# A change to a kernel

A Trainium2 kernel in raw Bass. Each change is traced through the code before it is run; then its result is given, and at the end why.

## The inputs

From the reference program:

~~~python
kernel_name = 'mk_xattn_ffn_d1_seqx_r4_6fd75a'
~~~

The reference program's inputs, by name, type and shape:

~~~text
x: float32 [1, 2048, 256]
ctx_1024: float32 [1, 1601, 256]
mask_BxS2_bk0: bool [1, 1601]
L0_xattn_ln_x_g: float32 [256]
L0_xattn_ln_x_b: float32 [256]
L0_xattn_ln_l_g: float32 [256]
L0_xattn_ln_l_b: float32 [256]
L0_xattn_q_gamma: float32 [64]
L0_xattn_k_gamma: float32 [64]
L0_xattn_W_q: float32 [256, 256]
L0_xattn_W_kv: float32 [256, 512]
L0_xattn_W_out: float32 [256, 256]
L0_xattn_b_out: float32 [256]
L0_ffn_w1: float32 [1024, 256]
L0_ffn_conv_w: float32 [1024, 1, 3]
L0_ffn_conv_b: float32 [1024]
L0_ffn_w2: float32 [256, 1024]
~~~

## The kernel

This version passes the check below. Parts that the changes do not touch are left out, as marked.

~~~python
from contextlib import ExitStack
import numpy as np
import concourse.bass as bass
from concourse import mybir
ALU = mybir.AluOpType
ACT = mybir.ActivationFunctionType
AX = mybir.AxisListType
F32 = mybir.dt.float32
F16 = mybir.dt.float16
BF16 = mybir.dt.bfloat16
I32 = mybir.dt.int32
U8 = mybir.dt.uint8
P = 128
ROUND = 12582912.0
HALF_AT = 1536.0
# ... lines 16 to 18 left out
QUANT_EPS = 1e-5
# ... lines 20 to 23 left out
class Chain:
    def __init__(self, engine, sem, before=0, passed=None):
        self.engine, self.sem, self.before, self.n, self.passed = engine, sem, before, 0, passed
    def __call__(self, instruction):
        self.n += 1
        instruction.then_inc(self.sem, 1)
        self.engine.wait_ge(self.sem, self.before + self.n)
        if self.passed is not None:
            self.engine.sem_inc(self.passed, 1)
# ... lines 33 to 37 left out
):
    S, D = x.shape[1], x.shape[2]
# ... lines 40 to 43 left out
    HID = w1.shape[0]
    T = S // P
# ... lines 46 to 51 left out
    NT = 2 * (XP + CP)
    QUAD = 4
    HP = H // 2
    OW = DH + 1
    CHUNK = 4 * P
    NCH = S // CHUNK
    SUB = CHUNK // P
    VW = 2 * DH + 1
    BT = 2
    BC = BT * P
    NB = T // BT
    FB = 4 * P
    NF = S // FB
    FT = FB // P
# ... lines 66 to 70 left out
    with es:
        def sb(name, shape, dt):
            return es.enter_context(nc.sbuf_tensor(name, shape, dt))
        def sem(name):
            return es.enter_context(nc.semaphore(name))
# ... lines 76 to 78 left out
        by = es.enter_context(nc.psum_tensor("by", [P, 512], F32))
        bank = [sc[0][:, 0, :], sc[0][:, 1, :], sc[1][:, 0, :], sc[1][:, 1, :], heads[:, 0, :], heads[:, 1, :], bx[:, :], by[:, :]]
        xs = sb("xs", [P, NT, D], F32)
# ... lines 82 to 118 left out
        fst = sb("fst", [P, 4, 6], F32)
        fmv = sb("fmv", [P, 4, 2], F32)
        frs = sb("frs", [P, 2, 4], F32)
# ... lines 122 to 128 stand in the diff
            at[0] += words
            assert at[0] <= arena.shape[1]
            return arena[:, at[0] - words:at[0]]
# ... lines 132 to 150 left out
        y_late = [y, probf[:, 0:2 * D].rearrange("p (t d) -> p t d", t=2)]
# ... lines 152 to 166 left out
        uq = [qf[:, 2 * HID + n * HID // 2:2 * HID + (n + 1) * HID // 2].bitcast(F16) for n in range(2)]
        ores = [cbuf[:, (2 + n) * BT * D:(3 + n) * BT * D].rearrange("p (t d) -> p t d", t=BT) for n in range(2)]
        probh = arena[:, 0:QUAD * 2 * CHUNK].bitcast(BF16).rearrange("p (k e c two) -> p k e c two", k=QUAD, e=2, two=2)[:, :, :, :, 1]
        names = """w_norm w_rest w_proj mask_in w_ffn pairs_in ident_ready consts zero_ready count_step
            count_ready scale_ready limit_ready max_ps max_step max_taken qst_ready kq_ready shift_col shift_ps
            shift_ready kb_ready col_in stats_step rstd_step rstd_ready z_ready zt_ready
            lnt_ready kc_ready v_ps proj_ready raw_ready vhi_ready vlo_ready sq_ready ss_ready rms_ready qkn_ready
            qkt_ready kh_ready kl_ready qh_ready ql_ready wabs_ready wsum_ps wmean_step
# ... lines 175 to 181 stand in the diff
        scores_ready = [sem(f"scores_ready{j}") for j in range(QUAD)]
        exp_done = [sem(f"exp_done{j}") for j in range(QUAD)]
        rest_ready = [sem(f"rest_ready{j}") for j in range(QUAD)]
# ... lines 185 to 190 stand in the diff
        block = es.enter_context(nc.Block())
        pq = bank[0].rearrange("p (t g c) -> p t g c", t=2, g=HP)
        zt = bank[1].rearrange("p (k t c) -> p k t c", k=KD, t=2)
# ... lines 194 to 199 left out
        uqt = [t[:, 0:512].bitcast(F16) for t in ut]
# ... lines 201 to 204 left out
        def product_bank(n, t):
            return ob[t % 2 if n == NF - 1 else 0]
        row_banks = [(bx[:, :], by[:, :]), (bank[0], bank[1]), (bank[4], bank[5])]
# ... lines 208 to 217 stand in the diff
        def quads_of(engine):
            engine.wait_ge(s["count_ready"], 1)
            return engine.value_load(counti[64:65, 0:1], min_val=1, max_val=CP // 2) + XP // 2
# ... lines 221 to 247 left out
        def _(sp):
            sp.dma_start(xs[:, 0:2, :], xt[:, 0:2, :]).then_inc(d_x[0], 16)
            sp.dma_start(wqkv[:, :, 0:INNER], w_q.rearrange("(k p) n -> p k n", p=P)).then_inc(s["w_proj"], 16)
            sp.dma_start(wqkv[:, :, INNER:3 * INNER], w_kv.rearrange("(k p) n -> p k n", p=P)).then_inc(s["w_proj"], 16)
            for n in range(1, XP):
                sp.dma_start(xs[:, 2 * n:2 * n + 2, :], xt[:, 2 * n:2 * n + 2, :]).then_inc(d_x[n], 16)
# ... lines 254 to 261 left out
            sp.dma_start(xs[0:CREST, T + 2 * CFULL, :], crow[0:CREST, :]).then_inc(d_c[CFULL], 16)
# ... lines 263 to 270 left out
            for d in d_x + d_c:
                sp.wait_ge(d, 16)
                sp.sem_inc(s["pairs_in"], 1)
            nq = quads_of(sp)
            def stage_keys(g, n, i, first=False):
                for pr in range(2):
                    if not first:
                        wait(sp, scores_ready[2 * pr + 1], n)
                        sp.sem_inc(s["passed"], 1)
                    sp.dma_start(kst[:, pr, :, :, :], kk[:, g, bass.ds(i * QUAD + 2 * pr, 2), :, :]).then_inc(k_staged[pr], 16)
            def stage_queries(c, g):
                cols = bass.ds(c * CHUNK, CHUNK)
                sp.dma_start(qs[:, g, 0, :], qh[:, g, cols]).then_inc(q_staged[g], 16)
                sp.dma_start(qs[:, g, 1, :], ql[:, g, cols]).then_inc(q_staged[g], 16)
# ... lines 285 to 292 left out
            sp.sem_inc(s["passed"], 1)
# ... lines 294 to 298 left out
            sp.sem_inc(s["passed"], 1)
# ... lines 300 to 319 left out
            for n in range(NB - 1):
                sp.wait_ge(s["res_ready"], n * BT + BT)
                sp.dma_start(outt[:, n * BT:(n + 1) * BT, :], ores[n % 2]).then_inc(stored[n % 2], 16)
            for t in range(BT):
                sp.wait_ge(s["res_ready"], (NB - 1) * BT + t + 1)
                sp.dma_start(outt[:, (NB - 1) * BT + t:(NB - 1) * BT + t + 1, :], ores[1][:, t:t + 1, :]).then_inc(stored[1], 16)
            sp.wait_ge(stored[0], 16 * (NB // 2))
            sp.wait_ge(stored[1], 16 * (NB // 2 - 1 + BT))
        @block.gpsimd
        def _(pool):
# ... lines 330 to 332 left out
            g.affine_select(out=ident[:], in_=ident[:], compare_op=ALU.not_equal, fill=1.0, base=0,
# ... lines 334 to 336 left out
            g.memset(halves[:], -0.5).then_inc(s["consts"], 1)
            g.memset(ones[:], 1.0).then_inc(s["consts"], 1)
            g.memset(one16[:], 1.0).then_inc(s["consts"], 1)
# ... lines 340 to 346 stand in the diff
                pool.sem_inc(s["passed"], 1)
                if kind == "latent":
                    g.tensor_scalar(rs[:, 0, :], mv[:, :, 1], 1.0 + LN_EPS, LN_EPS * LN_EPS, ALU.mult, ALU.add).then_inc(s["rstd_step"], 1)
                else:
                    g.tensor_scalar(rs[:, 0, :], mv[:, :, 1], LN_EPS, None, ALU.add).then_inc(s["rstd_step"], 1)
                pool.wait_ge(s["rstd_step"], n + 1)
                pool.sem_inc(s["passed"], 1)
                g.tensor_tensor(rs[:, 1, :], rs[:, 0, :], halves[:, 0:2], ALU.pow).then_inc(s["rstd_ready"], 1)
            def heads_scale(n, g0):
# ... lines 356 to 358 left out
                g.tensor_tensor(f[2], f[0], halves[:, :].rearrange("p (t g) -> p t g", t=2)[:, :, g0:], ALU.pow).then_inc(s["rms_ready"], 1)
# ... lines 360 to 369 left out
            def prep_scale(b, cols=slice(0, 2)):
                pool.wait_ge(s["prep_step"], 4 * b + 4)
                pool.sem_inc(s["passed"], 1)
# ... lines 373 to 381 stand in the diff
                pool.wait_ge(s["w_rest"], 64)
                step = Chain(pool, s["bias_step"], 0)
                step(g.tensor_copy(bparts[:, 0, :], bout[:, 0, :]))
                step(g.tensor_tensor(bout[:, 1, :], bout[:, 0, :], bparts[:, 0, :], ALU.subtract))
                step(g.tensor_copy(bparts[:, 1, :], bout[:, 1, :]))
                step(g.tensor_tensor(bout[:, 0, :], bout[:, 1, :], bparts[:, 1, :], ALU.subtract))
                step(g.tensor_copy(bparts[:, 2, :], bout[:, 0, :]))
                for i in range(3):
                    last = g.tensor_scalar(bparts[:, i, :], bparts[:, i, :], ident[0:3, i:i + 1], None, ALU.mult)
                step(last)
                step(g.tensor_tensor(bparts[:, 0, :], bparts[:, 0, :], bparts[:, 1, :], ALU.add))
                step(g.tensor_tensor(bparts[:, 3, :], bparts[:, 0, :], bparts[:, 2, :], ALU.add))
# ... lines 394 to 408 left out
        def _(dve):
# ... lines 410 to 426 left out
            def key_bias():
                dve.wait_ge(s["col_in"], 16 * (CFULL + 1))
                e.tensor_scalar(kb[:, T:NT], mcol[:, :], -MASKED, MASKED + SHIFT, ALU.mult, ALU.add).then_inc(s["kb_ready"], 1)
            def gamma_product():
# ... lines 431 to 436 left out
                e.tensor_scalar(counti[64:65, 1:2], grow[64:65, DH:DH + 1], float(DH) ** 0.5, SAFE,
                                ALU.mult, ALU.is_gt).then_inc(s["limit_ready"], 1)
# ... lines 439 to 441 left out
            def stats(n):
# ... lines 443 to 448 left out
                dve.sem_inc(s["passed"], 1)
                for t in range(2):
                    e.bn_stats(st[:, t, :], token_tile(n, t)).then_inc(s["stats_step"], 1)
                for t in range(2):
                    dve.wait_ge(s["stats_step"], n * 4 + 2)
                    dve.sem_inc(s["passed"], 1)
# ... lines 455 to 462 left out
            def squares(n, g0):
# ... lines 464 to 466 left out
                e.tensor_scalar(ss[:, 0, :].rearrange("p (t g) -> p t g", t=2)[:, :, g0:],
                                ss[:, 1, :].rearrange("p (t g) -> p t g", t=2)[:, :, g0:],
                                1.0 / DH, RMS_EPS * RMS_EPS, ALU.mult, ALU.max).then_inc(s["ss_ready"], 1)
            def v_low(n):
                wait(dve, "vhi_ready", n + 1)
                slots = bass.ds(2 * n, 2)
                e.tensor_tensor(v[:, slots, :, DH + 1:VW], pv, v[:, slots, :, 0:DH], ALU.subtract).then_inc(s["vlo_ready"], 1)
# ... lines 474 to 481 left out
            def k_low(n):
                wait(dve, "kh_ready", n + 1)
                slots = kk[:, :, bass.ds(2 * n, 2), :, :]
                e.tensor_tensor(slots[:, :, :, 1, :], pk.rearrange("p t g c -> p g t c"), slots[:, :, :, 0, :], ALU.subtract).then_inc(s["kl_ready"], 1)
            def q_low(n):
                wait(dve, "qh_ready", n + 1)
                cols = bass.ds(n * 2 * P, 2 * P)
# ... lines 489 to 517 left out
            def last_keys(i):
# ... lines 519 to 522 left out
                dve.sem_inc(s["passed"], 1)
                e.tensor_copy(slots[:, :, :, 0, :], src).then_inc(s["kc_ready"], 1)
                dve.wait_ge(s["kc_ready"], i + 1)
                e.tensor_tensor(slots[:, :, :, 1, :], src, slots[:, :, :, 0, :], ALU.subtract).then_inc(s["kl_ready"], 1)
            def remainder(n, j):
                dve.wait_ge(exp_done[j], n + 1)
                e.scalar_tensor_tensor(out=rest[:, j, :, :], in0=prob[:, j, :, :], scalar=SHRINK, in1=probh[:, j, :, :],
                                       op0=ALU.mult, op1=ALU.subtract).then_inc(rest_ready[j], 1)
            normed_heads(nq * 2 - 2, H, 0)
            squares(nq * 2 - 1, H)
            with dve.If(unsafe(dve) > 0):
# ... lines 534 to 540 left out
                for hp in range(HP):
                    with dve.Fori(0, T) as t:
                        cols = bass.ds(t * P, P)
                        e.tensor_copy(qst[:, 0, :], qh[:, hp, cols])
                        e.tensor_copy(qst[:, 1, :], ql[:, hp, cols]).then_inc(s["qst_ready"], 1)
                        for eh in range(2):
# ... lines 547 to 551 left out
                                dve.sem_inc(s["passed"], 1)
# ... lines 553 to 562 left out
                            e.tensor_scalar(y[:, 0, 0:1], largest_score[:, 0:1], -1.0, MASKED,
                                            ALU.mult, ALU.max).then_inc(s["shift_col"], 1)
# ... lines 565 to 577 left out
            def weights_summed(n):
                dve.wait_ge(s["w_ffn"], 32)
                half = (w1raw, w2raw)[n // 2][:, n % 2 * (HID * D // P // 2):(n % 2 + 1) * (HID * D // P // 2)]
                e.tensor_reduce(wsum[:, n:n + 1], half, AX.X, ALU.add, apply_absolute_value=True).then_inc(s["wabs_ready"], 1)
# ... lines 582 to 585 left out
            def weights_mean():
# ... lines 587 to 590 left out
                e.reciprocal(wmean[:, 2:4], wmean[:, 0:2]).then_inc(s["wmean_ready"], 2)
# ... lines 592 to 597 left out
            def sums_inverted(v):
                dve.wait_ge(s["out_ready"], v + 1)
                e.reciprocal(rec[:, :, :], wide[:, :, :, DH]).then_inc(s["rec_step"], 1)
            def heads_weighed(v, c, hp):
                dst = att[:, bass.ds(c * SUB, SUB), hp * 2 * DH:(hp + 1) * 2 * DH].rearrange("p s (e d) -> p e s d", e=2)
                dve.wait_ge(s["rec_step"], v + 1)
                dve.sem_inc(s["passed"], 1)
                for eh in range(2):
                    last = e.tensor_tensor(dst[:, eh, :, :], wide[:, eh, :, 0:DH],
                                           rec[:, eh, :].rearrange("p (s a) -> p s a", a=1).to_broadcast([P, SUB, DH]), ALU.mult)
                last.then_inc(s["heads_done"], 1)
# ... lines 609 to 616 left out
            def tile_of(b, t):
                return xs[:, bass.ds(b * 2 + t, 1), :].rearrange("p a d -> p (a d)")
            def add_attention(b):
                dve.wait_ge(s["y_ps"], b + 1)
                e.tensor_tensor(pair_of_tiles(b), rows_bank(b)[1].rearrange("p (t d) -> p t d", t=2), pair_of_tiles(b), ALU.add).then_inc(s["x1_ready"], 1)
            def row_stats(b, c0=0):
                dve.wait_ge(s["x1_ready"], b + 1)
                dve.sem_inc(s["passed"], 1)
                for t in range(2):
                    e.bn_stats(fst[:, c0 + t, :], tile_of(b, t)).then_inc(s["prep_step"], 1)
            def row_moments(b, c0=0):
                dve.wait_ge(s["prep_step"], 4 * b + 2)
                dve.sem_inc(s["passed"], 1)
                for t in range(2):
                    e.bn_aggr(fmv[:, c0 + t, :], fst[:, c0 + t, :]).then_inc(s["prep_step"], 1)
            def row_normed(b):
                dve.wait_ge(s["rstd2_ready"], b + 1)
                dve.sem_inc(s["passed"], 1)
                for t in range(2):
                    last = e.tensor_scalar(y[:, t, :], tile_of(b, t), fmv[:, t, 0:1], frs[:, 1, t:t + 1], ALU.subtract, ALU.mult)
                last.then_inc(s["row_step"], 1)
            def row_largest(b):
                dve.wait_ge(s["row_step"], 7 * b + 1)
                e.tensor_reduce(fq[:, 0, 0:2], y, AX.X, ALU.max, apply_absolute_value=True).then_inc(s["row_step"], 1)
            def row_scale(b):
                dve.wait_ge(s["row_step"], 7 * b + 2)
                e.tensor_scalar(fq[:, 1, 0:2], fq[:, 0, 0:2], QUANT_EPS, 1.0 / 127.0, ALU.max, ALU.mult).then_inc(s["row_step"], 1)
            def row_inverse(b):
                dve.wait_ge(s["row_step"], 7 * b + 3)
                e.reciprocal(fq[:, 2, 0:2], fq[:, 1, 0:2]).then_inc(s["row_step"], 1)
            def row_rounded(b):
                dve.wait_ge(s["row_step"], 7 * b + 4)
                dve.sem_inc(s["passed"], 1)
                for t in range(2):
                    last = e.tensor_scalar(y[:, t, :], y[:, t, :], fq[:, 2, t:t + 1], ROUND, ALU.mult, ALU.add)
                last.then_inc(s["row_step"], 1)
            def row_scaled_back(b):
                dve.wait_ge(s["row_step"], 7 * b + 5)
                dve.sem_inc(s["passed"], 1)
                for t in range(2):
                    last = e.tensor_scalar(y[:, t, :], y[:, t, :], ROUND, fq[:, 1, t:t + 1], ALU.subtract, ALU.mult)
                last.then_inc(s["row_step"], 1)
            def row_high(b):
                dve.wait_ge(s["row_step"], 7 * b + 6)
                wait(dve, "xd_ps", b)
                e.tensor_copy(dq16[:, 0, :, :], y).then_inc(s["row_step"], 1)
            def row_low(b):
                dve.wait_ge(s["row_step"], 7 * b + 7)
                e.tensor_tensor(dq16[:, 1, :, :], y, dq16[:, 0, :, :], ALU.subtract).then_inc(s["dq_ready"], 1)
# ... lines 666 to 692 left out
            e.memset(xd[:, :, :, S + 1:S + 2], 0.0).then_inc(s["pad_done"], 1)
            with dve.Fori(0, NCH - 1) as c:
                for hp in range(HP):
                    b = c * HP + hp
                    first = nq * (b + HP)
# ... lines 698 to 702 left out
                    with dve.Fori(2, nq - 2) as i:
                        remainders(first + i)
                    remainder(first + nq - 2, 0)
                    row_normed(b)
                    remainder(first + nq - 2, 1)
                    row_largest(b)
                    row_scale(b)
                    remainder(first + nq - 2, 2)
                    row_inverse(b)
                    row_rounded(b)
                    remainder(first + nq - 2, 3)
                    row_scaled_back(b)
                    remainder(first + nq - 1, 0)
                    row_high(b)
# ... lines 717 to 724 stand in the diff
                    c = ct[n % 3][:, j, 1:FB]
                    e.scalar_tensor_tensor(out=c, in0=hb[(n * J + j) % 3][:, 0:FB - 1], scalar=cw[:, j, 0:1], in1=c,
                                           op0=ALU.mult, op1=ALU.add).then_inc(s["left_ready"], 1)
            def right_taps(n, k):
                for j in range(2 * k, 2 * k + 2):
                    dve.wait_ge(s["left_ready"], n * J + j + 1)
                    c = ct[n % 3][:, j, 0:FB - 1]
                    e.scalar_tensor_tensor(out=c, in0=hb[(n * J + j) % 3][:, 1:FB], scalar=cw[:, j, 2:3], in1=c,
                                           op0=ALU.mult, op1=ALU.add).then_inc(s["taps_done"], 1)
            def edge_products(n):
                dve.wait_ge(s["edge_ps"], n + 1)
                e.tensor_tensor(edges[:, :, :], edge_bank(n), cw[:, :, 0:3:2], ALU.mult).then_inc(s["edge_step"], 1)
            def edge_taps(n, k):
                js = slice(2 * k, 2 * k + 2)
                dve.wait_ge(s["edge_step"], n + 1)
                dve.wait_ge(s["taps_done"], n * J + 2 * k + 2)
                c = ct[n % 3][:, js, 0:FB:FB - 1]
                e.tensor_tensor(c, c, edges[:, js, :], ALU.add).then_inc(s["edge_done"], 1)
            def largest(n, t):
# ... lines 744 to 752 stand in the diff
                dve.wait_ge(s["scale_back"], m + 1)
                dve.wait_ge(s["o_ps"], m + 1)
# ... lines 755 to 774 stand in the diff
                e.tensor_scalar(fq[:, 1, 2 * i:2 * i + 2], fq[:, 0, 2 * i:2 * i + 2], QUANT_EPS, 1.0 / 127.0, ALU.max, ALU.mult).then_inc(late_step[i], 1)
            def late_inverted(i):
                dve.wait_ge(late_step[i], 3)
                e.reciprocal(fq[:, 2, 2 * i:2 * i + 2], fq[:, 1, 2 * i:2 * i + 2]).then_inc(late_inverse[i], 1)
            def late_scaled_back(i):
                dve.wait_ge(late_rounded[i], 1)
                for t in range(2):
                    c = 2 * i + t
                    last = e.tensor_scalar(y_late[i][:, t, :], y_late[i][:, t, :], ROUND, fq[:, 1, c:c + 1], ALU.subtract, ALU.mult)
                last.then_inc(late_step[i], 1)
            def late_high(i):
                dve.wait_ge(late_step[i], 4)
                e.tensor_copy(dq_late[i][:, 0, :, :], y_late[i]).then_inc(late_step[i], 1)
            def late_low(i):
# ... lines 789 to 794 stand in the diff
            right_taps(0, 1)
            add_attention(NB - 2)
            edge_taps(0, 0)
            edge_taps(0, 1)
# ... lines 799 to 816 stand in the diff
            edge_taps(0, 3)
            late_scaled_back(0)
            late_high(0)
# ... lines 820 to 823 left out
            for n in range(1, NF):
                for k in range(FT):
                    left_taps(n, k)
                    if k == 1:
# ... lines 828 to 846 stand in the diff
            a_ = nc.scalar
            with nc.allow_non_contiguous_dma(reason="a few hundred numbers, one per partition"):
                for i, (gain, bias) in enumerate(((ln_l_g, ln_l_b), (ln_x_g, ln_x_b))):
                    act.dma_start(lng[:, i, :, 0], gain.rearrange("(k p) -> p k", p=P)).then_inc(s["w_norm"], 16)
                    act.dma_start(lng[:, i, :, 1], bias.rearrange("(k p) -> p k", p=P)).then_inc(s["w_norm"], 16)
# ... lines 852 to 856 left out
            act.wait_ge(s["consts"], 1)
            a_.activation(largest_score[:, 0:1], halves[:, 0:1], ACT.Exp)
# ... lines 859 to 865 left out
            def gains(n, kind, par):
                wait(act, "zt_ready", n + 1)
                wait(act, "proj_ready", n - 1)
                for k in range(KD):
                    last = a_.activation(lnt[par][:, k, :, :], zt[:, k, :, :], ACT.Identity,
                                         scale=lng[:, kind, k, 0:1], bias=lng[:, kind, k, 1:2])
                last.then_inc(s["lnt_ready"], 1)
            def square(n, g0, par):
                wait(act, "raw_ready", n + 1)
                wait(act, "ss_ready", 2 * n)
                a_.activation(sq[:, :, g0:, :], raw[par][:, :, g0:, :], ACT.Square).then_inc(s["sq_ready"], 1)
            def k_high(n):
                wait(act, "qkt_ready", n + 1)
                a_.activation(kk[:, :, bass.ds(2 * n, 2), 0, :], pk.rearrange("p t g c -> p g t c"), ACT.Copy).then_inc(s["kh_ready"], 1)
            def v_high(n):
                wait(act, "v_ps", n + 1)
                a_.activation(v[:, bass.ds(2 * n, 2), :, 0:DH], pv, ACT.Copy).then_inc(s["vhi_ready"], 1)
            def q_high(n):
                cols = bass.ds(n * 2 * P, 2 * P)
                a_.activation(qh[:, :, cols].rearrange("p g (t c) -> p g t c", t=2), pq.rearrange("p t g c -> p g t c"),
                              ACT.Copy, scale=gq[:, 3:4]).then_inc(s["qh_ready"], 1)
# ... lines 887 to 907 left out
            def weights_rounded(w, half):
                src = (w1raw, w2raw)[w][:, half * (HID * D // P // 2):(half + 1) * (HID * D // P // 2)]
                act.wait_ge(s["wmean_ready"], 2)
                a_.activation(src, src, ACT.Identity, scale=wmean[:, 2 + w:3 + w], bias=shifts[:, 0:1]).then_inc(s["wround_ready"], 1)
            def weights_t(w, half):
                act.wait_ge(s["wt_ps"], w + 1)
                dst = w1t[:, half, :] if w == 0 else w2t[:, half * 4:(half + 1) * 4, :].rearrange("p j d -> p (j d)")
                a_.activation(dst, (bx if half == 0 else by)[:, :].bitcast(F16), ACT.Identity, bias=shifts[:, 1:2]).then_inc(s["wt_ready"], 1)
            def exponential(n, i, j):
                act.wait_ge(scores_ready[j], n + 1)
                act.sem_inc(s["passed"], 1)
                a_.activation(prob[:, j, :, :], sc[j % 2][:, :, :], ACT.Exp, bias=kb[:, bass.ds(i * QUAD + j, 1)]).then_inc(exp_done[j], 1)
# ... lines 920 to 922 left out
            def heads_t(b):
                act.wait_ge(s["ot_ps"], b + 1)
                a_.activation(ot.rearrange("p t k c -> p (t k c)"), rows_bank(b)[0], ACT.Copy).then_inc(s["ot_ready"], 1)
# ... lines 926 to 952 left out
            with act.Fori(0, NCH - 1) as c:
                for hp in range(HP):
                    b = c * HP + hp
                    first = nq * (b + HP)
# ... lines 957 to 964 left out
            def center(n, j):
                act.wait_ge(s["h_ps"], n * J + j + 1)
                if n > 2:
                    act.wait_ge(s["ut_ps"], (n - 2) * FT)
                a_.activation(ct[n % 3][:, j, :], hb[(n * J + j) % 3], ACT.Identity, scale=cw[:, j, 1:2],
                              bias=cb[:, j:j + 1]).then_inc(s["center_ready"], 1)
# ... lines 971 to 973 left out
            def silu(n, k):
                act.wait_ge(s["edge_done"], n * FT + k + 1)
                c = ct[n % 3][:, 2 * k:2 * k + 2, :]
                a_.activation(c, c, ACT.Silu).then_inc(s["u_ready"], 1)
            def quantize(n, t):
                m = n * FT + t
                act.wait_ge(s["uscale_ready"], m + 1)
                wait(act, "uqt_ps", m - 1)
                a_.activation(uf[t % 2], ut[turned(n, t)], ACT.Identity, scale=fu[:, 2, t:t + 1], bias=shifts[:, 0:1]).then_inc(s["uf_ready"], 1)
            def whole(n, t):
                m = n * FT + t
                act.wait_ge(s["uqt_ps"], m + 1)
                wait(act, "o_ps", m - 1)
                a_.activation(uq[t % 2], uqt[turned(n, t)], ACT.Identity, bias=shifts[:, 1:2]).then_inc(s["uq_ready"], 1)
            def late_heads_t(i):
# ... lines 989 to 994 stand in the diff
                    last = a_.activation(y_late[i][:, t, :], y_late[i][:, t, :], ACT.Identity, scale=fq[:, 2, 2 * i + t:2 * i + t + 1], bias=shifts[:, 2:3])
                last.then_inc(late_rounded[i], 1)
            center(0, 0)
            center(0, 1)
            late_heads_t(0)
            center(0, 2)
            center(0, 3)
# ... lines 1002 to 1012 stand in the diff
            silu(0, 3)
            center(1, 1)
            rows_t(NB - 2)
            center(1, 2)
            rows_t(NB - 1)
            for n in range(1, NF):
                center_ahead(n, 3)
                center_ahead(n, 4)
                quantize(n - 1, 0)
                whole(n - 1, 0)
                center_ahead(n, 5)
                center_ahead(n, 6)
                quantize(n - 1, 1)
                silu(n, 0)
                silu(n, 1)
                center_ahead(n, 7)
                whole(n - 1, 1)
# ... lines 1030 to 1054 stand in the diff
                wait(pe, "lnt_ready", n)
                for k in range(KD):
                    for t in range(2):
                        last = t_.transpose(zt[:, k, t, :], z[:, t, k * P:(k + 1) * P], ident[:, :])
# ... lines 1059 to 1099 left out
            def last_keys(i):
                n = nq * 2 - 2 + i
                pe.wait_ge(s["qkn_ready"], n + 1)
                pe.sem_inc(s["passed"], 1)
# ... lines 1104 to 1126 left out
            pe.sem_inc(s["passed"], 1)
            pe.wait_ge(s["raw_ready"], nq * 2)
            pe.sem_inc(s["passed"], 1)
            def all_operands():
                pe.wait_ge(s["kl_ready"], nq * 2)
                pe.sem_inc(s["passed"], 1)
                pe.wait_ge(s["vlo_ready"], nq * 2)
                pe.sem_inc(s["passed"], 1)
            vt = vs[:, :].rearrange("p (t n) -> p t n", n=VW)
            def largest_scores():
# ... lines 1137 to 1139 left out
                for hp in range(HP):
                    with pe.Fori(0, T) as t:
                        pe.wait_ge(s["qst_ready"], t + hp * T + 1)
                        pe.sem_inc(s["passed"], 1)
                        for eh in range(2):
                            m = (t + hp * T) * 2 + eh
                            rows = slice(eh * DH, (eh + 1) * DH)
                            with pe.Fori(0, nq) as i:
                                pe.wait_ge(s["kq_ready"], nq * m + i + 1)
                                pe.sem_inc(s["passed"], 1)
# ... lines 1150 to 1155 left out
            def score(c, hp, n, j, shifted, begins=False):
                if begins:
                    pe.wait_ge(q_staged[hp], c * 32 + 32)
                    pe.sem_inc(s["passed"], 1)
                if j % 2 == 0:
                    pe.wait_ge(k_staged[j // 2], n * 16 + 16)
                    pe.sem_inc(s["passed"], 1)
                wait(pe, exp_done[(j + 2) % QUAD], n + j // 2)
                pe.sem_inc(s["passed"], 1)
# ... lines 1165 to 1174 left out
            def values(hp, n, i, j, first, last_tile):
                pe.wait_ge(rest_ready[j], n + 1)
                for eh in range(2):
                    row = vt[:, bass.ds(i * (QUAD * H) + j * H + hp * 2 + eh, 1), :].rearrange("p a n -> p (a n)")
                    for sub in range(SUB):
                        hi = probh[:, j, eh, sub * P:(sub + 1) * P]
                        lo = rest[:, j, eh, sub * P:(sub + 1) * P]
                        o = heads[:, eh, sub * OW:(sub + 1) * OW]
                        t_.matmul(o, hi, row[:, 0:OW], start=first and sub == 0, stop=False, skip_group_check=True)
# ... lines 1184 to 1190 stand in the diff
                    wait(pe, "x1_ready", ahead)
                    bias_first(ahead)
                if first:
                    wait(pe, "heads_done", unit)
                if first and isinstance(unit, int) and unit == 0:
                    pe.wait_ge(s["kl_ready"], nq * 2 - 1)
                    pe.sem_inc(s["passed"], 1)
                    pe.wait_ge(s["vlo_ready"], nq * 2)
                    pe.sem_inc(s["passed"], 1)
                values(hp, n, i, 0, first, False)
                values(hp, n, i, 1, False, False)
                if between is not None:
                    between[0](between[1])
                c_, hp_ = (c, hp) if nxt in (None, ()) else nxt
# ... lines 1205 to 1210 stand in the diff
                pe.wait_ge(s["ost_ready"], b + 1)
                wait(pe, "xd_ready", b)
                for t in range(2):
# ... lines 1214 to 1224 left out
            def transpose_rows(b):
                pe.wait_ge(s["dq_ready"], b + 1)
                for t in range(2):
                    for k in range(KD):
                        for w in range(2):
# ... lines 1230 to 1235 stand in the diff
                if not shifted:
                    last_keys(0)
                for hp in range(HP):
                    base = nq * hp
                    quad(0, hp, hp, base, 0, True, None, shifted, (last_keys, 1) if hp == 0 and not shifted else None)
                    for i in range(1, 3 - hp):
                        quad(0, hp, hp, base + i, i, False, None, shifted)
                    with pe.Fori(3 - hp, nq - 1 - hp) as i:
                        quad(0, hp, hp, base + i, i, False, None, shifted)
                    if hp == 1:
                        transpose_weights(0)
                        quad(0, hp, hp, base + nq - 2, nq - 2, False, None, shifted)
                        transpose_weights(1)
                    quad(0, hp, hp, base + nq - 1, nq - 1, False, (0, 1) if hp == 0 else (1, 0), shifted).then_inc(s["out_ready"], 1)
# ... lines 1250 to 1252 left out
                def unit(cc, hp, nxt):
                    c = cc + 1
                    b = cc * HP + hp
                    base = nq * (b + HP)
                    quad(c, hp, b + HP, base, 0, True, None, shifted, ahead=b)
                    pe.wait_ge(s["wt_ready"], 4)
                    transpose_heads(b)
                    quad(c, hp, b + HP, base + 1, 1, False, None, shifted, (out_project, b))
# ... lines 1261 to 1267 stand in the diff
            def hidden(n, j):
                m = n * J + j
                pe.wait_ge(s["xd_ready"], min(NB - 2, 2 * n + 2) if n < NF - 1 else NB)
                wait(pe, "taps_done", m - 2)
                q = 0
                for k in range(KD):
                    for w in range(2):
                        last = t_.matmul(hb[m % 3], w1t[:, k, j * P:(j + 1) * P], xd[:, k, w, n * FB + 1:n * FB + 1 + FB],
                                         start=(q == 0), stop=(q == 3))
                        q += 1
                last.then_inc(s["h_ps"], 1)
# ... lines 1279 to 1281 left out
            def hidden_edges(n):
                pe.wait_ge(s["xd_ready"], min(NB, 2 * n + 3) if n else NB - 2)
                if n == 1:
                    pe.wait_ge(s["x1_ready"], NB)
                elif n > 1:
                    pe.wait_ge(s["uf_ready"], (n - 1) * FT)
# ... lines 1288 to 1295 left out
            def tokens_first(n, t):
                m = n * FT + t
                if m < 2:
                    pe.wait_ge(s["x1_ready"], NB - 1 + m)
                    pe.wait_ge(s["xd_ready"], NB - 1 + m)
# ... lines 1301 to 1307 stand in the diff
            def hidden_first(n, t):
                m = n * FT + t
                pe.wait_ge(s["uf_ready"], m + 1)
                for j in range(J):
                    last = t_.transpose(uqt[turned(n, t)][:, j * P:(j + 1) * P], uf[t % 2].bitcast(F16)[:, 2 * j * P:2 * (j + 1) * P:2], ident16[:, :])
# ... lines 1313 to 1319 stand in the diff
                for j in range(J):
                    last = t_.matmul(product_bank(n, t), uq[t % 2][:, j * P:(j + 1) * P], w2t[:, j, :], start=(j == 0), stop=(j == J - 1))
                last.then_inc(s["o_ps"], 1)
            def late_heads_first(i):
                b = NB - 2 + i
                pe.wait_ge(s["heads_done"], NCH * HP)
# ... lines 1326 to 1330 left out
            def late_project(i):
                b = NB - 2 + i
# ... lines 1333 to 1337 left out
            def late_rows_first(i):
                b = NB - 2 + i
# ... lines 1340 to 1343 left out
                            at_ = ((t * KD + k) * 2 + w) * P
                            last = t_.transpose(rows_bank(b)[0].bitcast(F16)[:, at_:at_ + P], dq_late[i][:, w, t, k * P:(k + 1) * P], ident16[:, :])
                last.then_inc(s["xd_ps"], 1)
# ... lines 1347 to 1354 stand in the diff
                late_heads_first(1)
                hidden(0, 3)
                late_project(0)
                hidden(0, 4)
                hidden(0, 5)
                late_project(1)
                hidden(0, 6)
                hidden(0, 7)
                hidden(1, 0)
# ... lines 1364 to 1371 left out
            hidden(1, 2)
# ... lines 1373 to 1375 left out
            for n in range(1, NF):
                for k in range(FT):
                    tokens_first(n - 1, k)
                    if k > 0:
                        hidden_first(n - 1, k - 1)
                    elif n > 1:
                        hidden_first(n - 2, FT - 1)
                    hidden_ahead(n, 2 * k + 3)
# ... lines 1384 to 1401 stand in the diff
            hidden_first(NF - 1, 3)
            second_product(NF - 1, 2)
            second_product(NF - 1, 3)
# ... lines 1405 to 1422 left out
~~~

## The check

Each version is built for the chip and then run in the instruction-level simulator with its race detector on. The run must end, and the outputs must be finite and agree with the reference within bounds. A version can fail by a data race, a semaphore race, a deadlock, NaN or inf, wrong values, a read of memory that it has not written, or a refusal by the build. The simulator fills memory that was never written with NaN and refuses most reads of bytes that still belong to an earlier tile.

## Change 1, to the kernel above

~~~diff
--- before.py
+++ after.py
@@ -122,7 +122,7 @@
         fq = sb("fq", [P, 3, 4], F32)
         fu = sb("fu", [P, 4, FT], F32)
         edges = sb("edges", [P, J, 2], F32)
-        shifts = sb("shifts", [P, 3], F32)
+        shifts = sb("shifts", [P, 4], F32)
         arena = sb("arena", [P, 11268], F32)
         at = [0]
         def view(words):
@@ -175,7 +175,7 @@
             wmean_ready wround_ready wq_ready wt_ps wt_ready out_ready rec_step
             heads_done ost_ready ot_ps ot_ready y_ps bias_step bias_ready x1_ready prep_step rstd2_step
             rstd2_ready dq_ready xd_ps xd_ready h_ps edge_ps center_ready left_ready taps_done edge_step edge_done
-            u_ready row_step ut_ps scale_step scale_back uscale_ready uf_ready uqt_ps uq_ready o_ps res_ready pad_done passed""".split()
+            u_ready row_step ut_ps scale_step scale_pool scale_back uscale_ready uf_ready uqt_ps uq_ready uq_late0 uq_late1 o_ps res_ready pad_done passed""".split()
         s = {n: sem(n) for n in names}
         d_x = [sem(f"x_in{i}") for i in range(XP)]
         d_c = [sem(f"c_in{i}") for i in range(CFULL + 1)]
@@ -185,6 +185,7 @@
         k_staged = [sem(f"k_staged{i}") for i in range(2)]
         q_staged = [sem(f"q_staged{i}") for i in range(HP)]
         late_step = [sem(f"late_step{i}") for i in range(2)]
+        late_normed = [sem(f"late_normed{i}") for i in range(2)]
         late_inverse = [sem(f"late_inverse{i}") for i in range(2)]
         late_rounded = [sem(f"late_rounded{i}") for i in range(2)]
         stored = [sem(f"stored{i}") for i in range(2)]
@@ -208,10 +209,20 @@
         def rows_bank(b):
             return row_banks[max(0, b - NB + 3) if isinstance(b, int) else 0]
         def turned(n, t):
-            return (n * FT + t) % 2 if n < NF - 1 else t % 3
+            return (n * FT + t) % 2 if n < NF - 1 else (2, 0, 1, 2)[t]
+        by_dve = [(NF - 2) * FT + 3, (NF - 1) * FT + 2]
+        def taken(m):
+            if m in by_dve:
+                return s[f"uq_late{by_dve.index(m)}"], 1
+            return s["uq_ready"], m + 1 - sum(k < m for k in by_dve)
         def turned_before(n, t):
             m = n * FT + t
-            return m - 2 if n < NF - 1 or t < 2 else m - 3
+            if n < NF - 1:
+                return m - 2
+            return (-1, m - 3, m - 3, m - 3)[t]
+        BY_POOL = (NF - 1) * FT - 1
+        def steps_before(m):
+            return m + max(0, m - BY_POOL)
         def wait(engine, name, value):
             if not isinstance(value, int) or value > 0:
                 engine.wait_ge(s[name] if isinstance(name, str) else name, value)
@@ -340,7 +351,8 @@
             g.memset(shifts[:, 0:1], ROUND_HALF).then_inc(s["consts"], 1)
             g.memset(shifts[:, 1:2], -HALF_AT).then_inc(s["consts"], 1)
             g.memset(shifts[:, 2:3], ROUND).then_inc(s["consts"], 1)
-            pool.wait_ge(s["consts"], 6)
+            g.memset(shifts[:, 3:4], -1.0).then_inc(s["consts"], 1)
+            pool.wait_ge(s["consts"], 7)
             def norm_scale(n, kind):
                 wait(pool, "stats_step", 4 * n + 4)
                 wait(pool, "z_ready", n)
@@ -373,9 +385,17 @@
                 step = Chain(pool, s["rstd2_step"], b, s["passed"])
                 step(g.tensor_scalar(frs[:, 0, cols], fmv[:, cols, 1], LN_EPS, None, ALU.add))
                 g.tensor_tensor(frs[:, 1, cols], frs[:, 0, cols], halves[:, 0:2], ALU.pow).then_inc(s["rstd2_ready"], 1)
+            def inverse_scale(m, t):
+                pool.wait_ge(s["scale_step"], steps_before(m) + 1)
+                g.tensor_scalar(fu[:, 1, t:t + 1], fu[:, 0, t:t + 1], QUANT_EPS, 1.0 / 127.0, ALU.max, ALU.mult).then_inc(s["scale_pool"], 1)
+                pool.wait_ge(s["scale_pool"], m + 1)
+                g.tensor_tensor(fu[:, 2, t:t + 1], fu[:, 1, t:t + 1], shifts[:, 3:4], ALU.pow).then_inc(s["uscale_ready"], 1)
             def scale_back(n, t):
                 m = n * FT + t
-                pool.wait_ge(s["scale_step"], 2 * m + 2)
+                if m < BY_POOL:
+                    inverse_scale(m, t)
+                else:
+                    pool.wait_ge(s["scale_step"], steps_before(m) + 2)
                 wait(pool, "res_ready", m - FT + 1)
                 g.tensor_tensor(fu[:, 3, t:t + 1], fu[:, 1, t:t + 1], wmean[:, 1:2], ALU.mult).then_inc(s["scale_back"], 1)
             def split_bias():
@@ -717,8 +737,6 @@
                     row_low(b)
                     for j in range(1, QUAD):
                         remainder(first + nq - 1, j)
-            sums_inverted(NCH * HP - 1)
-            heads_weighed(NCH * HP - 1, NCH - 1, HP - 1)
             def left_taps(n, k):
                 for j in range(2 * k, 2 * k + 2):
                     dve.wait_ge(s["center_ready"], n * J + j + 1)
@@ -744,9 +762,11 @@
                 m = n * FT + t
                 dve.wait_ge(s["ut_ps"], m + 1)
                 e.tensor_reduce(fu[:, 0, t:t + 1], ut[turned(n, t)], AX.X, ALU.max, apply_absolute_value=True).then_inc(s["scale_step"], 1)
-                dve.wait_ge(s["scale_step"], 2 * m + 1)
+                if m < BY_POOL:
+                    return
+                dve.wait_ge(s["scale_step"], steps_before(m) + 1)
                 e.tensor_scalar(fu[:, 1, t:t + 1], fu[:, 0, t:t + 1], QUANT_EPS, 1.0 / 127.0, ALU.max, ALU.mult).then_inc(s["scale_step"], 1)
-                dve.wait_ge(s["scale_step"], 2 * m + 2)
+                dve.wait_ge(s["scale_step"], steps_before(m) + 2)
                 e.reciprocal(fu[:, 2, t:t + 1], fu[:, 1, t:t + 1]).then_inc(s["uscale_ready"], 1)
             def result(n, t):
                 m = n * FT + t
@@ -755,20 +775,23 @@
                 wait(dve, stored[m // BT % 2], m // BT // 2 * 16)
                 e.scalar_tensor_tensor(out=ores[m // BT % 2][:, m % BT, :], in0=product_bank(n, t), scalar=fu[:, 3, t:t + 1], in1=xs[:, m, :],
                                        op0=ALU.mult, op1=ALU.add).then_inc(s["res_ready"], 1)
+            def whole(n, t):
+                m = n * FT + t
+                dve.wait_ge(s["uqt_ps"], m + 1)
+                dve.wait_ge(s["o_ps"], m - 1)
+                e.tensor_scalar(uq[t % 2], uqt[turned(n, t)], -HALF_AT, None, ALU.add).then_inc(taken(m)[0], 1)
             def result_before(n, k):
                 if k > 1:
                     result(n, k - 2)
                 elif n > 0:
                     result(n - 1, k + 2)
-            def late_normed(i):
+            def late_shift(i):
                 b = NB - 2 + i
                 dve.wait_ge(s["rstd2_ready"], b + 1)
-                for t in range(2):
-                    c = 2 * i + t
-                    last = e.tensor_scalar(y_late[i][:, t, :], tile_of(b, t), fmv[:, c, 0:1], frs[:, 1, c:c + 1], ALU.subtract, ALU.mult)
-                last.then_inc(late_step[i], 1)
+                cols = slice(2 * i, 2 * i + 2)
+                e.scalar_tensor_tensor(out=fq[:, 1, cols], in0=fmv[:, cols, 0], scalar=-1.0, in1=frs[:, 1, cols], op0=ALU.mult, op1=ALU.mult).then_inc(late_step[i], 1)
             def late_largest(i):
-                dve.wait_ge(late_step[i], 1)
+                dve.wait_ge(late_normed[i], 1)
                 e.tensor_reduce(fq[:, 0, 2 * i:2 * i + 2], y_late[i], AX.X, ALU.max, apply_absolute_value=True).then_inc(late_step[i], 1)
             def late_scale(i):
                 dve.wait_ge(late_step[i], 2)
@@ -789,6 +812,8 @@
                 dve.wait_ge(late_step[i], 5)
                 e.tensor_tensor(dq_late[i][:, 1, :, :], y_late[i], dq_late[i][:, 0, :, :], ALU.subtract).then_inc(s["dq_ready"], 1)
             left_taps(0, 0)
+            sums_inverted(NCH * HP - 1)
+            heads_weighed(NCH * HP - 1, NCH - 1, HP - 1)
             right_taps(0, 0)
             edge_products(0)
             left_taps(0, 1)
@@ -799,18 +824,18 @@
             row_stats(NB - 2, 0)
             row_moments(NB - 2, 0)
             left_taps(0, 2)
+            late_shift(0)
             right_taps(0, 2)
-            late_normed(0)
             add_attention(NB - 1)
             row_stats(NB - 1, 2)
+            edge_taps(0, 2)
+            row_moments(NB - 1, 2)
             late_largest(0)
-            edge_taps(0, 2)
             late_scale(0)
-            row_moments(NB - 1, 2)
             left_taps(0, 3)
             late_inverted(0)
+            late_shift(1)
             right_taps(0, 3)
-            late_normed(1)
             late_largest(1)
             late_scale(1)
             late_inverted(1)
@@ -828,19 +853,24 @@
                         edge_products(n)
                         edge_taps(n, 0)
                     right_taps(n, k)
+                    if n == NF - 1 and k == FT - 1:
+                        edge_taps(n, k)
                     result_before(n - 1, k)
-                    if k == FT - 1:
+                    if n < NF - 1 and k == FT - 1:
                         edge_taps(n, k)
                     largest(n - 1, k)
                     if 0 < k < FT - 1:
                         edge_taps(n, k)
             largest(NF - 1, 0)
+            largest(NF - 1, 1)
+            whole(NF - 2, 3)
             result(NF - 2, 2)
-            largest(NF - 1, 1)
+            largest(NF - 1, 2)
             result(NF - 2, 3)
-            largest(NF - 1, 2)
             largest(NF - 1, 3)
-            for t in range(FT):
+            result(NF - 1, 0)
+            whole(NF - 1, 2)
+            for t in range(1, FT):
                 result(NF - 1, t)
         @block.scalar
         def _(act):
@@ -989,6 +1019,13 @@
                 b = NB - 2 + i
                 act.wait_ge(s["ot_ps"], b + 1)
                 a_.activation(ot_late[i].rearrange("p t k c -> p (t k c)"), rows_bank(b)[0], ACT.Copy).then_inc(s["ot_ready"], 1)
+            def late_norm(i):
+                b = NB - 2 + i
+                act.wait_ge(late_step[i], 1)
+                for t in range(2):
+                    c = 2 * i + t
+                    last = a_.activation(y_late[i][:, t, :], xs[:, b * 2 + t, :], ACT.Identity, scale=frs[:, 1, c:c + 1], bias=fq[:, 1, c:c + 1])
+                last.then_inc(late_normed[i], 1)
             def late_rounding(i):
                 act.wait_ge(late_inverse[i], 1)
                 for t in range(2):
@@ -1002,11 +1039,13 @@
             late_heads_t(1)
             center(0, 4)
             center(0, 5)
+            late_norm(0)
             center(0, 6)
             silu(0, 0)
             silu(0, 1)
             center(0, 7)
             late_rounding(0)
+            late_norm(1)
             silu(0, 2)
             center(1, 0)
             late_rounding(1)
@@ -1030,25 +1069,29 @@
                 quantize(n - 1, 2)
                 center_ahead(n, 8)
                 silu(n, 2)
+                if n == NF - 1:
+                    break
                 whole(n - 1, 2)
                 center_ahead(n, 9)
                 silu(n, 3)
                 quantize(n - 1, 3)
                 center_ahead(n, 10)
                 whole(n - 1, 3)
+            silu(NF - 1, 3)
+            whole(NF - 2, 2)
+            quantize(NF - 2, 3)
             quantize(NF - 1, 0)
+            quantize(NF - 1, 1)
             whole(NF - 1, 0)
-            quantize(NF - 1, 1)
+            whole(NF - 1, 1)
             quantize(NF - 1, 2)
-            whole(NF - 1, 1)
             quantize(NF - 1, 3)
-            whole(NF - 1, 2)
             whole(NF - 1, 3)
         @block.tensor
         def _(pe):
             t_ = nc.tensor
             pe.wait_ge(s["ident_ready"], 3)
-            pe.wait_ge(s["consts"], 6)
+            pe.wait_ge(s["consts"], 7)
             pe.wait_ge(s["w_proj"], 32)
             def transpose_z(n):
                 wait(pe, "z_ready", n + 1)
@@ -1184,7 +1227,7 @@
                         t_.matmul(o[:, 0:DH], hi, row[:, OW:VW], start=False, stop=False, skip_group_check=True)
                         mm = t_.matmul(o, lo, row[:, 0:OW], start=False, stop=last_tile, skip_group_check=True)
                 return mm
-            def quad(c, hp, unit, n, i, first, nxt, shifted, between=None, ahead=None):
+            def quad(c, hp, unit, n, i, first, nxt, shifted, between=None, ahead=None, then=None):
                 score(c, hp, n, 2, shifted)
                 score(c, hp, n, 3, shifted)
                 if ahead is not None:
@@ -1205,6 +1248,8 @@
                 if nxt != ():
                     score(c_, hp_, n + 1, 0, shifted, nxt is not None)
                     score(c_, hp_, n + 1, 1, shifted)
+                if then is not None:
+                    then(n)
                 values(hp, n, i, 2, False, False)
                 return values(hp, n, i, 3, False, nxt is not None)
             def transpose_heads(b):
@@ -1230,6 +1275,12 @@
                             at_ = ((t * KD + k) * 2 + w) * P
                             last = t_.transpose(rows_bank(b)[0].bitcast(F16)[:, at_:at_ + P], dq16[:, w, t, k * P:(k + 1) * P], ident16[:, :])
                 last.then_inc(s["xd_ps"], 1)
+            def first_products(n):
+                for j in (1, 3):
+                    pe.wait_ge(exp_done[j], n + 1)
+                    pe.sem_inc(s["passed"], 1)
+                hidden(0, 0)
+                hidden(0, 1)
             def attention(shifted):
                 score(0, 0, 0, 0, shifted, True)
                 score(0, 0, 0, 1, shifted)
@@ -1261,7 +1312,8 @@
                     quad(c, hp, b + HP, base + 2, 2, False, None, shifted)
                     with pe.Fori(3, nq - 1) as i:
                         quad(c, hp, b + HP, base + i, i, False, None, shifted)
-                    quad(c, hp, b + HP, base + nq - 1, nq - 1, False, nxt, shifted, (transpose_rows, b)).then_inc(s["out_ready"], 1)
+                    quad(c, hp, b + HP, base + nq - 1, nq - 1, False, nxt, shifted, (transpose_rows, b),
+                         then=first_products if nxt == () else None).then_inc(s["out_ready"], 1)
                 for cc in range(NCH - 1):
                     unit(cc, 0, (cc + 1, 1))
                     unit(cc, 1, (cc + 2, 0) if cc < NCH - 2 else ())
@@ -1301,7 +1353,8 @@
                 if t == 1 and n < NF - 1:
                     pe.wait_ge(s["edge_step"], n + 2)
                 pe.wait_ge(s["u_ready"], n * FT + FT)
-                wait(pe, "uq_ready", turned_before(n, t) + 1)
+                if turned_before(n, t) >= 0:
+                    pe.wait_ge(*taken(turned_before(n, t)))
                 for j in range(J):
                     last = t_.transpose(ut[turned(n, t)][:, j * P:(j + 1) * P], ct[n % 3][:, j, t * P:(t + 1) * P], ident[:, :])
                 last.then_inc(s["ut_ps"], 1)
@@ -1313,7 +1366,7 @@
                 last.then_inc(s["uqt_ps"], 1)
             def second_product(n, t):
                 m = n * FT + t
-                pe.wait_ge(s["uq_ready"], m + 1)
+                pe.wait_ge(*taken(m))
                 wait(pe, "res_ready", m - (n == NF - 1 and t > 0))
                 if m == 0:
                     pe.wait_ge(s["edge_step"], 1)
@@ -1347,8 +1400,6 @@
             def first_block():
                 pe.wait_ge(s["xd_ready"], NB - 2)
                 pe.wait_ge(s["pad_done"], 1)
-                hidden(0, 0)
-                hidden(0, 1)
                 hidden(0, 2)
                 hidden_edges(0)
                 late_heads_first(0)
@@ -1384,18 +1435,21 @@
                     hidden_ahead(n, 2 * k + 4)
                     if k == 0 and n > 1:
                         hidden_edges(n)
+                    if n == NF - 1 and k == FT - 1:
+                        continue
                     if k > 0:
                         second_product(n - 1, k - 1)
                     elif n > 1:
                         second_product(n - 2, FT - 1)
             tokens_first(NF - 1, 0)
+            tokens_first(NF - 1, 1)
+            second_product(NF - 2, 2)
             hidden_first(NF - 2, 3)
-            tokens_first(NF - 1, 1)
-            second_product(NF - 2, 3)
             hidden_first(NF - 1, 0)
             tokens_first(NF - 1, 2)
+            hidden_first(NF - 1, 1)
             tokens_first(NF - 1, 3)
-            hidden_first(NF - 1, 1)
+            second_product(NF - 2, 3)
             second_product(NF - 1, 0)
             hidden_first(NF - 1, 2)
             second_product(NF - 1, 1)
~~~

### Trace

1. The hunks, in order.
- `shifts` grows to 4 columns (4 bytes per partition more).
- New semaphores: `scale_pool`, `uq_late0`, `uq_late1`, `late_normed[0..1]`.
- `turned` and `turned_before` change for block NF-1. `by_dve`, `taken`, `BY_POOL` and `steps_before` are added.
- `shifts[:, 3:4]` is set to -1, and the `consts` waits become 7.
- Pool gains `inverse_scale`, which writes `fu[:,1]` and `fu[:,2]` and increments `uscale_ready`.
- DVE: the last `heads_weighed` moves behind `left_taps(0, 0)`. `largest` returns early for m < BY_POOL. `whole` and `late_shift` are added, and the late order and tail are rearranged.
- ACT: `late_norm` is added and the tail rearranged.
- PE: `first_products` runs inside the last quad, waits use `taken`, and the tail is rearranged.

2. Constants. Increments of `consts` that are visible: halves, ones, one16 and four columns of `shifts`, which is 7. Both quoted waits ask for 7. Pool reads `shifts[:, 3:4]` only after its own `pool.wait_ge(s["consts"], 7)`, so the operand is written. All operands of `inverse_scale` are `[P,1]` in SBUF, which Pool may access.

3. Does `scale_step` count right? Let B = BY_POOL = (NF-1)*FT-1.
- For m < B, `largest` gives one increment; from B on it gives two.
- `steps_before(B)` = B. `steps_before(B+1)` = B+2, which equals B single increments plus B's two. `steps_before(B+2)` = B+4.
- Pool waits `+1` for m < B and `+2` afterwards.
- Only DVE increments `scale_step`, and only Pool increments `scale_pool`, which reaches m+1 at m. The counts agree.

4. Does `uq_ready` count right? `by_dve` = [B, B+3].
- `taken(B-1)` is `uq_ready` ≥ B, met by ACT's first B `whole` calls.
- `taken(B)` is `uq_late0` ≥ 1.
- `taken(B+1)` is `uq_ready` ≥ B+1, met by ACT's `whole(NF-1, 0)`.
- `taken(B+4)` is B+5-2 = B+3, and ACT's last `whole` gives B+3.
Each of these semaphores has one incrementing engine, so splitting `whole` between ACT and DVE leaves no wait open to two producers.

5. Does `uscale_ready` have one producer too? It does not.
- Pool: `g.tensor_tensor(fu[:, 2, ...], ..., ALU.pow).then_inc(s["uscale_ready"], 1)` for m = 0..B-1.
- DVE: `e.reciprocal(fu[:, 2, ...]).then_inc(s["uscale_ready"], 1)` for m = B and above.
- ACT: `act.wait_ge(s["uscale_ready"], m + 1)`.
The critical wait is `quantize(NF-2, 2)`, with m = B-1, asking for B. The intended set is Pool's B increments. With B-1 of them plus DVE's increment for B, the value is also B. The question is whether DVE's increment for B must follow Pool's for B-1.

6. DVE's side of that question, in the loop trip n = NF-1.
- k = 2: `largest(NF-2, 2)` does the reduce for B-1, increments `scale_step` to B and returns.
- `edge_taps(n, 2)` follows and waits on `edge_step` and `taps_done`, both DVE's own.
- k = 3: `left_taps(n, 3)` waits for `center_ready` up to j = 7. ACT issues `center_ahead(n, 7)` before `whole(n-1, 1)` and before `quantize(n-1, 2)`, so this does not imply the inverse of B-1.
- `right_taps` and `edge_taps(n, 3)` wait on DVE's own counters.
- `result(NF-2, 1)`, m = B-2, waits `scale_back` ≥ B-1. That is Pool's `scale_back` of B-2, which stands in Pool's code before `inverse_scale(B-1)`. Its `o_ps` ≥ B-1 comes from `second_product(NF-2, 1)`, issued by PE at k = 2.
- `largest(NF-2, 3)`, m = B, waits `ut_ps` ≥ B+1.

7. PE's side. `ut_ps` B+1 comes from `tokens_first(NF-2, 3)`. It waits `taken(B-2)`, which is ACT's `whole(NF-2, 1)`, issued before `quantize(NF-2, 2)`. The first PE instruction that needs `uscale_ready` of B-1 is `hidden_first(NF-2, 2)`, through `uf_ready` ≥ B. In trip k = 3 it stands after `tokens_first(n - 1, 3)`. Earlier at k = 2, `hidden_first(n-1, 1)` needs only `uf_ready` ≥ B-1. The body of `hidden_ahead` is not printed; `hidden` itself waits on `xd_ready` and `taps_done`, neither of which carries Pool's inverse.

8. So DVE can pass its reduce, its scale and its reciprocal for B while Pool is still in `inverse_scale(B-1)`. Pool reads `scale_step` ≥ B, then does two dependent instructions; nothing DVE does waits for them. The engines are independent processors ordered only by semaphores, as the Trainium skill's architecture page says. If DVE's increment arrives first, ACT's `quantize(NF-2, 2)` passes at B and reads `fu[:, 2, 2]` before Pool writes it. Likely timing favours Pool, since DVE has the k = 3 taps in between, but that is no ordering. This is a wait that two different increments can meet.

9. The reuse of `fu` elsewhere. In the tail, DVE writes `fu[:, 1, 2]` in `largest(NF-1, 2)` while Pool's `scale_back` of B-1 reads the old value. `result(NF-2, 2)` precedes it and waits `scale_back` ≥ B, so that closes. Likewise `result(NF-2, 3)` precedes `largest(NF-1, 3)`. For column 1, `tokens_first(NF-1, 1)` waits `taken(B-1)`, intended to follow Pool's inverse of B-1 and so its earlier `scale_back` of B-2; that leans on the ambiguous wait.

10. Tail deadlock.
- `silu(NF-1, 3)` needs `edge_done`, given before `largest(NF-2, 3)`.
- `tokens_first(NF-1, 1)` needs ACT's `whole(NF-2, 2)`, served by `hidden_first(NF-2, 2)`.
- `largest(NF-1, 2)` needs `tokens_first(NF-1, 2)`, which needs DVE's earlier `whole(NF-2, 3)`.
- `second_product(NF-1, 2)` needs `res_ready` B+2, from `result(NF-1, 0)`, placed before DVE's `whole(NF-1, 2)`.
No cycle appears.

11. The late norm. `late_shift` forms -mean*rstd in `fq[:, 1]`. `late_norm` reads it under `late_step` ≥ 1, and `late_scale` overwrites it only after `late_largest`, which waits `late_normed`. `late_rounding(0)` precedes `late_norm(1)` on ACT, and DVE's `late_inverted(0)` needs nothing from the latter. This closes.

12. `first_products` waits `exp_done[1]` and `exp_done[3]` at n+1, which frees `sc[1]`; the definition of `hb` is not printed. `hidden` reads columns from 1, so the missing `pad_done` wait leaves out no byte it reads here. ACT's `center(0, 0)` may now run beside the last `values`; where `ct` lies is not printed, so no finding rests on it.

13. Weighing: the `uscale_ready` handover from Pool to DVE at m = B is visible in printed lines and holds independently of data. The possible overlap of `ct` is unseen and ranks below it. No cycle or illegal operand was found. The forecast is that the detector will report a semaphore race on `uscale_ready`, at ACT's wait for B.

Verdict before the run: it fails with a semaphore race (chance of passing: 20 in 100).

### Result

The version failed with a semaphore race.

~~~text
SemaphoreRace: DVE (I-2682) increments semaphore 181:uscale_ready from 11 to 12 and is not ordered after Activation (I-3666)'s wait for it >= 11, which can be met by Pool (I-858) (incremented it to 11) and also by this update: on hardware the wait may pass after either.
~~~

## Trying a fix

Steps 5 to 8 found this: B is 11, ACT's wait for `uscale_ready` >= 11 belongs to `quantize(NF - 2, 2)`, and DVE's reciprocal for m = 11 makes the update to 12. A wait on Pool's eleventh increment before that reciprocal supplies the missing order.

~~~diff
--- before.py
+++ after.py
@@ -768,4 +768,6 @@
                 e.tensor_scalar(fu[:, 1, t:t + 1], fu[:, 0, t:t + 1], QUANT_EPS, 1.0 / 127.0, ALU.max, ALU.mult).then_inc(s["scale_step"], 1)
                 dve.wait_ge(s["scale_step"], steps_before(m) + 2)
+                if m == BY_POOL:
+                    dve.wait_ge(s["uscale_ready"], m)
                 e.reciprocal(fu[:, 2, t:t + 1], fu[:, 1, t:t + 1]).then_inc(s["uscale_ready"], 1)
             def result(n, t):
~~~

Before DVE's first increment only Pool can raise `uscale_ready`, so DVE's wait for 11 has one meaning, and its increment to 12 follows every increment ACT counted. Pool's `inverse_scale(10)` needs only DVE's earlier reduce and results already given, so no cycle forms. Later DVE increments follow in its own order. The recounted tail closes; what remains is a fault in unprinted lines that the race hid. Chance of passing: 86 in 100.

The patched version passed the check.

The pass confirms that DVE's wait for `uscale_ready` at 11 removes the race and that neither a second race nor a deadlock lay behind it in the simulator; the patched version was not run on a chip. It cures the fault: Pool's inverse for m = 10 is complete before DVE's first increment. It gives up one overlap, DVE's reciprocal for m = 11 beside that inverse. No run tested the change's other hunks alone.

## Why change 1 failed

The deciding rule is the checker's: an increment that a wait did not count, but by which it can also be met, must be ordered after that wait or after the increments it counted. In the passing kernel DVE alone produced `uscale_ready`, in queue order. A chip would be harmed too on that interleaving (not run): the Trainium skill's architecture page says engines synchronize only through semaphores, and ACT would scale by the value left from m = 6.

The trace in hindsight. The forecast was right. Steps 5 to 8 decided it. Step 9 is false in resting column 1 on the ambiguous wait alone: `result(NF-2, 1)` waits `scale_back` 10 and precedes `largest(NF-1, 1)` on DVE, so Pool's read for m = 9 is ordered without `uscale_ready`. Step 12 left `ct` open on unprinted lines. The patched version passes with those lines unchanged, so the checker finds neither that overlap nor a tail deadlock; the chip is not settled by this.

To carry over. When part of a scalar step moves to another engine, check whether both engines still increment one semaphore, and at the handover count ask whether the second engine's first increment is ordered after the wait meant for the first engine's last, or after the increments that this wait counts.
